# A change to a kernel

A Trainium2 kernel in raw Bass. Each change is traced through the code before it is run; then its result is given, and at the end why.

## The inputs

The reference program's inputs, by name, type and shape:

~~~text
L0_attn_x: float32 [4, 1024, 512]
L0_attn_norm1_w: float32 [512]
L0_attn_wq: float32 [512, 256]
L0_attn_wk: float32 [512, 256]
L0_attn_wv: float32 [512, 512]
L0_attn_w_ig: float32 [512, 8]
L0_attn_b_ig: float32 [8]
L0_attn_w_fg: float32 [512, 8]
L0_attn_b_fg: float32 [8]
L0_attn_w_og: float32 [512, 512]
L0_attn_mh_w: float32 [512]
L0_attn_w_out: float32 [512, 512]
L0_attn_norm2_w: float32 [512]
L0_attn_w_gate: float32 [512, 2048]
L0_attn_w_up: float32 [512, 2048]
L0_attn_w_down: float32 [2048, 512]
L0_ffn_lut: float32 [16]
L0_ffn_gate_idx: int32 [1376, 512]
L0_ffn_up_idx: int32 [1376, 512]
L0_ffn_down_idx: int32 [512, 1376]
~~~

## The kernel

This version passes the check below. Parts that the changes do not touch are left out, as marked.

~~~python
import concourse.bass as bass
from concourse import mybir
from contextlib import ExitStack
import numpy as np
P = 128
D = 512
KT = D // P
H = 8
DQ = 32
DV = 64
VS = DV + 1
G = 2
HG = H // G
BATCH, SEQ = 4, 1024
TOK = 512
NB = TOK // P
HALVES = SEQ // TOK
FF, INTER, LUT = 2048, 1376, 16
NF = -(-INTER // P)
NFP = 12
NM = FF // P
# ... lines 22 to 79 left out
    def __init__(self, sem, per_pass, names, credit=0, ahead=0):
        self.sem, self.per_pass, self.names, self.credit, self.ahead = sem, per_pass, names, credit, ahead
# ... lines 82 to 84 left out
        b, half = at
# ... lines 86 to 93 left out
    def __init__(self, sem, per_pass, names, early, credit=0):
# ... lines 95 to 103 left out
class Tiles:
    def __init__(self, sems, per_pass, done):
        self.gate = Steps(sems["pe_gate"], per_pass, ["done"], credit=done)
        self.up = Steps(sems["pe_up"], per_pass, ["done"], credit=2 + done)
        self.down = Steps(sems["pe_down"], per_pass, ["done"], credit=2 + done)
        self.tanh = Steps(sems["act_tanh"], per_pass, ["done"], credit=done)
        self.hid = Steps(sems["act_hid"], per_pass, ["hi"], credit=done)
        self.gated = Steps(sems["vec_gate"], per_pass, ["done"], credit=1 + done)
        self.hm = Steps(sems["vec_hm"], per_pass, ["done"], credit=1 + done)
        self.low = Steps(sems["pool_hid"], per_pass, ["lo"], credit=1 + done)
def program(nc, x, w_attn, w_gates, norm1, b_gates, mh_w, norm2, w_mlp, lut, idx, out):
# ... lines 115 to 117 left out
    with ctx:
        def sb(name, shape, dt=f32):
            return ctx.enter_context(nc.sbuf_tensor(name, shape, dt))
        def sem(name):
            return ctx.enter_context(nc.semaphore(name))
# ... lines 123 to 130 left out
        WQ = [sb(f"qk_w_{s}", [P, KT, D], f32r) for s in ("hi", "lo")]
        with nc.sbuf_tensor("look_w", [P, 16, D], f32) as look_w:
# ... lines 133 to 135 left out
        WVO = [sb(f"vo_w_{s}", [P, 2, KT, D], f32r) for s in ("hi", "lo")]
        WO = [sb(f"out_w_{s}", [P, KT, D], f32r) for s in ("hi", "lo")]
# ... lines 138 to 142 left out
        with nc.sbuf_tensor("first_rows", [P, 12, D], f32) as first_rows:
            pass
        W3 = sb("gud", [P, 2, 3, 2, D], f32r)
        XN = [sb(f"xn_{i}", [P, NB, D]) for i in range(2)]
        XH = [[sb(f"act{i}_{s}", [P, KT, TOK], f32r) for s in ("hi", "lo")] for i in range(2)]
        th = sb("th", [P, TOK])
        hm = sb("hm", [P, TOK])
# ... lines 150 to 155 stand in the diff
        va = sb("va", [P, NB * H * VS + P - VS])
        qbd = sb("qbd", [P, HG, P])
        ar = sb("ar", [P, HG, P])
# ... lines 159 to 173 left out
        tf = sb("tf", [P, NB, H])
        ef = sb("ef", [P, NB, H])
        st6 = sb("st6", [P, NB, 6])
# ... lines 177 to 182 stand in the diff
        rh = sb("rh", [P, H])
        ident = sb("ident", [P, P])
        maskd = sb("maskd", [P, P])
# ... lines 186 to 195 left out
        def og(half):
            return XN[1 - half]
        def rows(at):
            o = first_rows[:, 8:12, :] if here(at, SECOND) else XN[1 - at[1]]
# ... lines 200 to 214 left out
        to = [th, hm]
        ix = raw_gu[:, 0, :].rearrange("p (a n) -> p a n", a=2).bitcast(i32)
        yz = raw_gu[:, 1, :].rearrange("p (a n) -> p a n", a=2)
        xn_first = first_rows[:, 0:NB, :]
        ar2, ex2, ct2, qbd2 = [first_rows[:, NB + i, :].rearrange("p (h n) -> p h n", h=HG) for i in range(4)]
        rest = [look_w[:, i * NB:(i + 1) * NB, :] for i in range(4)]
# ... lines 221 to 226 left out
        ACC = [ctx.enter_context(nc.psum_tensor(f"acc{i}", [P, D], f32)) for i in range(NB)]
# ... lines 228 to 235 left out
        ld_dn = [sem(f"ld_dn{i}") for i in range(2)]
# ... lines 237 to 270 left out
        vec_w = sem("vec_w")
# ... lines 272 to 290 left out
        act_qkT = Steps(sem("act_qkT"), NB, ["part", "done"])
        act_v = Steps(sem("act_v"), NB, ["done"])
        act_o = Steps(sem("act_o"), NB, ["done"])
# ... lines 294 to 299 stand in the diff
        vec_o = Steps(sem("vec_o"), NB, ["done"])
        vec_qkT = Steps(sem("vec_qkT"), NB, ["lo"], credit=-NB)
        vec_unit = FirstAhead(sem("vec_unit"), UNITS, ["weights", "before", "heads", "update", "state"], 1)
        vec_norm = Steps(sem("vec_norm"), NB, ["size", "floor", "inverse", "divided", "squares", "sums", "mean", "scaled", "gated"])
        vec_hoT = Steps(sem("vec_hoT"), NB, ["lo"])
        vec_x1 = Steps(sem("vec_x1"), NB, ["x1", "stats", "mv", "ms", "ms2"])
# ... lines 306 to 316 stand in the diff
        pool_norm = Steps(sem("pool_norm"), NB, ["root"])
        pool_x1 = Steps(sem("pool_x1"), NB, ["root"])
        pool_ln = Steps(sem("pool_ln"), 1, ["root", "root1"], ahead=1)
        vec_rest = Steps(sem("vec_rest"), 2 * NB, ["done"], credit=1 - BATCH * HALVES * 2 * NB)
# ... lines 321 to 331 left out
        GHO = Tiles(tile_sems, NF, BATCH * HALVES * (NM - NF))
        POOL_CONSTS = 9
        IDENT_DONE = 3
        FIRST, SECOND, TAIL = (0, 0), (0, 1), (BATCH, 0)
        def here(at, place):
            return isinstance(at[0], int) and at == place
        def previous(at):
            return at[0], at[1] - 1
# ... lines 340 to 375 left out
        def raw_part(m):
            return raw_mlp[:, (0, 2, 1, 3)[m % 4], 0:3 * D].rearrange("p (g n) -> p g n", g=3)
        def pick(at, u, even, odd):
            return odd if here(at, FIRST) and u % 2 else even
        def xt_bank(at, i):
            return ACC[2 + i % 2] if here(at, FIRST) else (B, A, GB, UB)[i]
        def ho_bank(at, i):
            return B if not here(at, FIRST) else UB if i < NB - 1 else GB
        def pj_bank(at, n):
            return ACC[2 + n % 2] if here(at, SECOND) and n < 2 * NB else AB[n % 2]
        def chunk_stored(e, at, i):
            e.wait_ge(st_qk[i], at[0] * (HALVES * 32) + (at[1] * 32 + 32))
# ... lines 388 to 392 left out
        def stack_loaded(at, u):
            return at[0] * (HALVES * NB * 96) + ((at[1] - 1) * NB + u // 2 + 1) * 96
        def max_loaded(at, j):
            return at[0] * (HALVES * NB * 8) + (at[1] * NB // 2 + j // 2 + 1) * 16
        def raw_w(kind, k):
            return XN[1][:, k, :] if kind == 1 else raw_gu[:, k // 2, (k % 2) * D:(k % 2 + 1) * D]
        def w_part(s, kind):
            return WQ[s] if kind == 0 else WVO[s][:, kind - 1, :, :] if kind < 3 else WO[s]
        def loads(of, at, t):
            b, half = at
            if of is MLP:
                return b * (NM * 16) + ((half * NM + t) // 2 + 1) * 16
            done = BATCH * HALVES * (NM - NF) // 2
            return b * (NF * 16) + (done + (half * NF + t) // 2 + 1) * 16
        def slot(of, at, t):
            return (at[1] * (NM if of is MLP else NF) + t) % 2
        PRE = (0, -1)
        def tiles_left(e, steps, at):
            if not here(at, FIRST):
                e.wait_ge(steps.sem, steps.before(previous(at)))
        def wait(e, steps, at, k, name="done"):
            e.wait_ge(steps.sem, steps.of(at, k, name))
        block = ctx.enter_context(nc.Block())
        @block.sync
        def _(sp):
            sp.sem_inc(ld_x[0], 16)
            sp.sem_inc(st_w, 16)
            for i in range(NB):
                sp.sem_inc(st_qk[i], 32)
            for z in range(2):
                sp.sem_inc(st_out[z], 16)
                sp.sem_inc(ld_gu[z], 16 * NM // 2)
                sp.sem_inc(ld_dn[z], 16 * NM // 2)
            for i in (2, 3):
                sp.dma_start(XN[0][:, i, :], x[i * P:(i + 1) * P, :]).then_inc(ld_first[i], 16)
# ... lines 428 to 602 left out
            sp.dma_start(ghost_parts[NF - 1, pad:P, 4 * D:6 * D], va[pad:P, 0:2 * D]).then_inc(st_pad, 16)
            sp.wait_ge(ld_vo[0], 32 + 32 * HALVES * (BATCH - 1))
            sp.wait_ge(ld_vo[1], 32 * HALVES * (BATCH - 1))
            sp.wait_ge(st_xt, 32 * (BATCH * HALVES - 1))
            sp.wait_ge(st_x1, 16 * BATCH * HALVES)
            blocks = [(BATCH + n // HALVES, n % HALVES) for n in range(BATCH * HALVES)]
            for n, at in enumerate(blocks):
                half = at[1]
                for t in range(NF):
# ... lines 612 to 618 left out
                    if t in (1, 2) and n + 1 < len(blocks):
                        if t == 1 and n:
                            wait(sp, GHO.up, blocks[n - 1], NF - 1)
# ... lines 622 to 624 left out
                    if t == 3:
                        if n:
                            wait(sp, vec_out, blocks[n - 1], NB - 1)
                            sp.dma_start(rows_of(out, (n - 1) * TOK), rest[1 - half]).then_inc(st_out[1 - half], 16)
                        else:
                            wait(sp, vec_out, (BATCH, -1), NB - 1)
                            sp.dma_start(rows_of(mlp_rows, (BATCH * HALVES - 1) * TOK), XN[0][:]).then_inc(st_mlp[0], 16)
                    if t == 4:
                        sp.wait_ge(st_out[half], 16 * (n // 2 + 1))
                        sp.dma_start(rest[half], rows_of(x, n * TOK)).then_inc(ld_rest[0], 16)
                    if t == 5:
                        sp.wait_ge(vec_rest.sem, vec_rest.before(at))
                        sp.dma_start(rest[2], rows_of(x1_rows, n * TOK)).then_inc(ld_rest[1], 16)
                    if t == 6:
# ... lines 639 to 641 left out
                        sp.dma_start(rest[3], rows_of(mlp_rows, n * TOK)).then_inc(ld_rest[2], 16)
            last = blocks[-1]
            for i in range(NB):
                first = (BATCH * HALVES - 1) * TOK + i * P
                wait(sp, vec_out, last, i)
                sp.dma_start(out[first:first + P, :], rest[last[1]][:, i, :]).then_inc(st_out[last[1]], 16)
# ... lines 648 to 650 left out
        def _(pe):
            pe.sem_inc(pe_unit.sem, 1)
            pe.sem_inc(MLP.up.sem, 2)
            pe.sem_inc(MLP.down.sem, 2)
# ... lines 655 to 663 left out
            def toks(i):
                return slice(i * P, (i + 1) * P)
            def proj(at, n, begin=0, end=3 * KT):
                kind, i = n // NB, n % NB
                if begin:
# ... lines 669 to 675 stand in the diff
                    pass
                elif n < 2:
                    wait(pe, vec_xT, previous(at), NB - 2 + n, "lo")
                elif n < NB + 2:
                    wait(pe, act_qk, at, n - 2, "k")
                elif n < 2 * NB + 2:
                    wait(pe, act_v, at, n - 2 - NB)
                else:
# ... lines 684 to 689 stand in the diff
                    mm.then_inc((pe_qk, pe_v, pe_o)[kind].sem, 1)
            def transposes(dst, srcs, stage):
                for k, s in enumerate(srcs):
                    mm = pe.transpose(dst[:, k * P:(k + 1) * P], s, ident[:])
                mm.then_inc(stage.sem, 1)
            def q_k_T(at, i):
                wait(pe, act_qk, at, i, "k")
                if i:
                    wait(pe, act_qkT, at, i - 1, "done")
                    if not here(at, FIRST):
                        wait(pe, vec_qkT, at, i - 1, "lo")
# ... lines 701 to 704 left out
            def unit_1(at, u):
# ... lines 706 to 719 left out
                if u % 2 and u >= 3:
                    wait(pe, vec_hoT, at, u // 2 - 1, "lo")
# ... lines 722 to 743 left out
            def ho_T(at, i):
# ... lines 745 to 749 left out
                elif i < NB - 1:
                    wait(pe, vec_hoT, at, i - 1, "lo")
                else:
                    wait(pe, act_qkT, SECOND, NB - 1, "done")
                    wait(pe, vec_qkT, SECOND, NB - 1, "lo")
                f = hn[:, :, :].rearrange("p h d -> p (h d)")
                transposes(ho_bank(at, i), [f[:, k * P:(k + 1) * P] for k in range(KT)], pe_hoT)
            def out_proj(at, i):
                wait(pe, vec_hoT, at, NB - 1, "lo")
# ... lines 759 to 767 left out
                split((ACC[i] if here(at, FIRST) else AB[i % 2])[:], [pair(XH[at[1]], S_, k, toks(i)) for k in range(KT)],
                      [pair(WO, S_, k, S_) for k in range(KT)]).then_inc(pe_out.sem, 1)
            def h2_T(at, i):
# ... lines 771 to 774 left out
                    wait(pe, vec_x1, at, i + 2, "x1")
                else:
                    wait(pe, vec_h2S, at, i - 2, "scaled")
# ... lines 778 to 784 stand in the diff
                    if i >= 2:
                        wait(pe, vec_xT, at, i - 2, "lo")
                elif i < 2:
                    wait(pe, vec_h2S, at, i + 2, "scaled")
                else:
                    wait(pe, MLP.gated if i == 2 else MLP.hm, previous(at), NM - 1)
                transposes(xt_bank(at, i), [src[:, i, k * P:(k + 1) * P] for k in range(KT)], pe_xT)
            def gate(of, at, t, act, stage=None):
                z = slot(of, at, t)
                if of is MLP and here(at, FIRST):
                    pe.wait_ge(mlp_lo[0], t + 1)
                else:
                    pe.wait_ge(ld_gu[z], loads(of, at, t))
                if t == 0 and stage:
                    wait(pe, act_qkT, stage, NB - 1, "done")
                    wait(pe, vec_qkT, stage, NB - 1, "lo")
                else:
                    wait(pe, of.gated, at, t - 1)
                if t == 0:
                    if of is MLP:
                        wait(pe, vec_h2T, at, NB - 1, "lo")
                        if not stage:
                            wait(pe, vec_xT, at, NB - 1, "lo")
                    elif here(at, TAIL):
                        wait(pe, vec_xT, previous(at), NB - 1, "lo")
                    else:
                        n = (at[0] - BATCH) * HALVES + at[1]
                        pe.wait_ge(ld_xt[n % 2], 32 * ((n + 1) // 2))
                    pe.sem_inc(pe_passed, 1)
                split(GB[:], [(W3[:, z, 0, 0, toks(k)], W3[:, z, 0, 1, toks(k)]) for k in range(KT)],
                      [pair(act, S_, k, S_) for k in range(KT)]).then_inc(of.gate.sem, 1)
            def up(of, at, t, act, stage=None):
                z = slot(of, at, t)
                if t == 0 and stage:
                    wait(pe, vec_rows, stage, 0, "factors")
                else:
# ... lines 821 to 826 stand in the diff
                    pe.wait_ge(vec_out.sem, vec_out.before(at))
                    if here(at, FIRST):
                        wait(pe, vec_h2S, at, NB - 1, "scaled")
                if of is MLP and here(at, FIRST):
                    pe.wait_ge(mlp_lo[1], t + 1)
                else:
                    pe.wait_ge(ld_dn[z], loads(of, at, t))
                wait(pe, of.hid, at, t, "hi")
                for i in range(NB):
                    for n in range(2):
                        pe.matmul(ACC[i][:], HH[0][:, toks(i)], W3[:, z, 2, n, :], start=t == 0 and n == 0, stop=False)
                wait(pe, of.low, at, t, "lo")
                for i in range(NB):
                    mm = pe.matmul(ACC[i][:], HH[1][:, toks(i)], W3[:, z, 2, 0, :], start=False, stop=t == last)
                mm.then_inc(of.down.sem, 1)
# ... lines 842 to 853 stand in the diff
                wait(pe, act_gates, at, 0, "logits")
                pe.sem_inc(pe_passed, 1)
                for i in range(NB):
                    mm = pe.transpose(UB[:, i * 4 * H:(i + 1) * 4 * H], gts(at)[:, toks(i)], ident[0:4 * H, 0:4 * H])
                mm.then_inc(pe_gates.sem, 1)
            def gate_rows(at):
                wait(pe, act_gates, at, 0, "log")
                if here(at, SECOND):
                    wait(pe, vec_hoT, FIRST, NB - 2, "lo")
                pe.sem_inc(pe_passed, 1)
                for i in range(NB):
                    mm = pe.transpose(UB[0:40, toks(i)], gt[:, i, :], ident[:])
                mm.then_inc(pe_gates.sem, 1)
            def factors(at):
                wait(pe, act_gates, at, 0, "exps")
                wait(pe, vec_rows, at, 0, "a")
                pe.sem_inc(pe_passed, 1)
# ... lines 871 to 978 left out
            for b in range(1, BATCH):
                for half in range(HALVES):
# ... lines 981 to 984 left out
            for n in range(BATCH * HALVES):
                at = (BATCH + n // HALVES, n % HALVES)
                for t in range(NF):
                    gate(GHO, at, t, XH[at[1]])
                    up(GHO, at, t, XH[at[1]])
# ... lines 990 to 996 stand in the diff
                wait(act, pe_xT, at, i)
                if not here(at, PRE) and not here(at, FIRST):
                    wait(act, MLP.up, previous(at), NM - 1)
                act.activation(XH[1 - at[1] % 2][0][:, :, i * P:(i + 1) * P], xt_bank(at, i)[:].rearrange("p (k n) -> p k n", k=KT),
                               ACT.Copy).then_inc(act_xT.sem, 1)
            def tanh(of, at, t, stage=None):
# ... lines 1003 to 1005 left out
                act.wait_ge(of.hm.sem, of.hm.of(at, t, "done") - 1)
                act.activation(th[:], GB[:], ACT.Tanh, scale=0.5).then_inc(of.tanh.sem, 1)
            def hid(of, at, t):
# ... lines 1009 to 1014 stand in the diff
                act.wait_ge(ld_const, 16 * 4)
                act.wait_ge(ld_wg, 16)
                for k in range(KT):
                    act.activation(WG[:, k, 0, :], raw_dn[:, k * 2 * H:(k + 1) * 2 * H], ACT.Copy, scale=n1[:, k:k + 1])\
                        .then_inc(act_w, 1)
            def weights_hi(kind):
                for k in range(KT):
                    if kind == 1:
                        act.wait_ge(ld_wv[k // 2], 16)
                    else:
                        act.wait_ge(ld_wr[k // 2], (16, 0, 32, 48)[kind])
                    if kind < 3:
                        act.activation(w_part(0, kind)[:, k, :], raw_w(kind, k), ACT.Copy, scale=n1[:, k:k + 1]).then_inc(act_w, 1)
                    else:
                        act.activation(w_part(0, kind)[:, k, :], raw_w(kind, k), ACT.Copy).then_inc(act_w, 1)
            def mlp_hi_(m, part):
                z = m % 2
                act.wait_ge(ld_mlp[m % 4], 16 * (m // 4 + 1))
                if m >= 2:
                    act.wait_ge((st_gu, st_dn)[part][z], 16 * (m // 2))
                    wait(act, (MLP.up, MLP.down)[part], FIRST, m - 2)
                kinds = slice(2, 3) if part else slice(0, 2)
                act.activation(W3[:, z, kinds, 0, :], raw_part(m)[:, kinds, :], ACT.Copy).then_inc(mlp_hi[part], 1)
# ... lines 1038 to 1047 left out
            def look_step(at, n, what):
# ... lines 1049 to 1070 left out
                else:
# ... lines 1072 to 1075 left out
                    ins = act.activation(level_of(n, what), bit0(), ACT.Identity, bias=lt[:, 2 * what:2 * what + 1],
                                         scale=ld[:, what:what + 1])
                ins.then_inc(look_act, 1)
                if what == "z" and n + 1 < (LEFT if here(at, TAIL) else PER_PAIR):
                    if n:
                        act.wait_ge(look_act, in_act(at, n - 1, "m3"))
                        act.wait_ge(look_b0, count(at, PER_PAIR, n))
                        act.sem_inc(act_passed, 1)
                    load_idx(at, n + 1)
            def upper(at, n):
                act.wait_ge(look_vec, in_vec(at, n, STEPS_V))
                if n > span_of(look_kind(at))[0]:
                    pair_stored(act, at, n - 1)
                act.activation(pair[:, 0, :].bitcast(f32r), level_of(n, 2), ACT.Copy).then_inc(ghost_hi, 1)
# ... lines 1090 to 1098 stand in the diff
                wait(act, pe_gates, at, 0, "logits")
                if here(at, SECOND):
                    wait(act, vec_o, FIRST, NB - 1)
                act.activation(gts(at)[:, :], UB[0:4 * H, :], ACT.Copy).then_inc(act_gates.sem, 1)
            def gate_logs(at):
                wait(act, vec_rows, at, 0, "biased")
                act.activation(gt[:, :, 0:H], gn2[:, :, 0:H], ACT.Tanh, scale=1 / CAP).then_inc(act_gates.sem, 1)
                act.activation(tf[:, :, :], gn2[:, :, H:], ACT.Tanh, scale=1 / CAP).then_inc(act_gates.sem, 1)
                wait(act, act_gates, at, 0, "tanh_f")
                act.activation(ef[:, :, :], tf[:, :, :], ACT.Exp, scale=-CAP).then_inc(act_gates.sem, 1)
                wait(act, act_gates, at, 0, "exp")
                act.activation(gt[:, :, 32:40], ef[:, :, :], ACT.Ln, bias=1.0).then_inc(act_gates.sem, 1)
            def gate_rows(at):
                wait(act, pe_gates, at, 0, "rows")
                if here(at, FIRST):
                    act.wait_ge(vec_w, 3 * KT)
# ... lines 1115 to 1118 left out
                act.activation(rows(at)[1], UB[32:40, :], ACT.Copy).then_inc(act_gates.sem, 1)
            def exps(at):
# ... lines 1121 to 1123 left out
                act.activation(rwe[96:96 + H, :], rows(at)[2], ACT.Copy).then_inc(act_gates.sem, 1)
# ... lines 1125 to 1128 left out
            def load_max(at, j):
                if j == 0:
                    act.wait_ge(st_max, at[0] * (HALVES * 16) + (at[1] * 16 + 16))
# ... lines 1132 to 1135 left out
            def qk(at, i):
# ... lines 1137 to 1143 left out
                act.activation(qn(at, i), bank[:, 0:H * DQ], ACT.Copy, scale=R1[:, 1, i:i + 1]).then_inc(act_qk.sem, 1)
                act.activation(kn_(at)[:, i, :], bank[:, H * DQ:], ACT.Copy, scale=R1[:, 0, i:i + 1]).then_inc(act_qk.sem, 1)
            def qkT_(at, i):
                wait(act, pe_qkT, at, i)
                both = GB[:, :].rearrange("p (z g n) -> p z g n", z=2, g=G)
                if here(at, FIRST):
                    for z in range(2):
                        act.activation(qkT_first[:, z, :, i * P:(i + 1) * P], both[:, z], ACT.Copy).then_inc(act_qkT.sem, 1)
# ... lines 1152 to 1154 left out
                act.activation(part_rows(at, i)[0], GB[:], ACT.Copy).then_inc(act_qkT.sem, 1)
                act.activation(qT[:, :, i * P:(i + 1) * P], both[:, 0], ACT.Copy).then_inc(act_qkT.sem, 1)
            def store_qk(at, i):
                if here(at, FIRST):
                    return
                wait(act, vec_qkT, at, i, "lo")
# ... lines 1161 to 1163 left out
            def v(at, i):
# ... lines 1165 to 1167 left out
                act.activation(va_(at)[:, i * H * VS:(i + 1) * H * VS].rearrange("p (h d) -> p h d", h=H)[:, :, 0:DV],
                               pj_bank(at, NB + i)[:].rearrange("p (h d) -> p h d", h=H), ACT.Copy,
                               scale=r1[at[1]][:, 0, i:i + 1]).then_inc(act_v.sem, 1)
# ... lines 1171 to 1216 left out
            def qbd_(at, u):
# ... lines 1218 to 1221 left out
                for h in range(HG):
                    act.activation(pick(at, u, qbd, qbd2)[:, h, :], qkT_first[:, 0, g, j * P:(j + 1) * P], ACT.Copy,
                                   scale=bdm[:, h:h + 1]).then_inc(act_qbd.sem, 1)
            def unit(at, u):
# ... lines 1226 to 1234 left out
                for h in range(HG):
                    ins = act.activation(pick(at, u, ex, ex2)[:, h, :], mq[:, j % 2, g * HG + h, :], ACT.Exp,
                                         bias=rn[:, c + h:c + h + 1], scale=-1.0)
# ... lines 1238 to 1242 left out
            def units_first():
# ... lines 1244 to 1284 left out
                for i in range(NB):
# ... lines 1286 to 1288 left out
                    act.activation(XH[0][0][:, :, i * P:(i + 1) * P], ct[:, :, :] if i % 2 else qbd[:, :, :],
                                   ACT.Copy).then_inc(act_h2T.sem, 1)
# ... lines 1291 to 1295 left out
            def tiles(at):
                mb = previous(at)
                stage = None if here(at, TAIL) else at
                def h2_T(i):
                    wait(act, vec_h2S, at, i, "scaled")
                    wait(act, pe_out, at, i)
                    act.activation(XH[at[1]][0][:, :, i * P:(i + 1) * P], ct[:, :, :] if i % 2 else qbd[:, :, :],
                                   ACT.Copy).then_inc(act_h2T.sem, 1)
                for t in range(NM):
# ... lines 1305 to 1322 left out
                    if looks(at) and not stage:
                        if t == 0:
                            act.wait_ge(ld_vo[0], 32 + 32 * HALVES * (BATCH - 1))
                            act.wait_ge(ld_vo[1], 32 * HALVES * (BATCH - 1))
# ... lines 1327 to 1335 left out
                if stage:
                    for i in range(NB):
                        x_T(at, i)
                hid(MLP, mb, NM - 1)
# ... lines 1340 to 1342 left out
            for b in range(1, BATCH):
                for half in range(HALVES):
# ... lines 1345 to 1349 left out
            tiles(TAIL)
            for n in range(BATCH * HALVES):
# ... lines 1352 to 1358 stand in the diff
                dve.sem_inc(steps.sem, 1)
            def ln_stats(at, xs, par, loads):
                if not here(at, PRE):
                    dve.wait_ge(ld_x[par], loads)
                for i in range(NB):
                    if here(at, PRE):
                        dve.wait_ge(ld_first[i], 16)
                    dve.bn_stats(st6[:, i, :], xs[:, i, :]).then_inc(vec_ln.sem, 1)
                wait(dve, vec_ln, at, 0, f"stats{NB - 1}")
                dve.sem_inc(vec_passed, 1)
                for i in range(NB):
                    dve.bn_aggr(mv[:, i, :], st6[:, i, :]).then_inc(vec_ln.sem, 1)
# ... lines 1371 to 1386 stand in the diff
            def gates_lo():
                for k in range(KT):
                    dve.wait_ge(act_w, k + 1)
                    dve.scalar_tensor_tensor(WG[:, k, 1, :], raw_dn[:, k * 2 * H:(k + 1) * 2 * H], n1[:, k:k + 1],
                                             WG[:, k, 0, :].bitcast(f32), ALU.mult, ALU.subtract).then_inc(vec_w, 1)
            def weights_lo(kind, ks=range(KT)):
                for k in ks:
                    dve.wait_ge(act_w, (kind + 1) * KT + k + 1)
                    dve.scalar_tensor_tensor(w_part(1, kind)[:, k, :], raw_w(kind, k), n1[:, k:k + 1],
# ... lines 1396 to 1415 stand in the diff
            def const(ins):
                nonlocal n
                n += 1
                ins.then_inc(vec_const, 1)
            const(dve.tensor_reduce(bdm[:], ident[:].rearrange("p (h d) -> p h d", h=HG), AX.X, ALU.add))
            const(dve.tensor_copy(rep[:, :, :], ident[0:H, 0:H].unsqueeze(2).to_broadcast([H, H, DQ])))
            const(dve.tensor_scalar(mhb[:], mhb[:], 0.5, None, ALU.mult))
            const(dve.tensor_tensor(ld[:], lt[:, 1::2], lt[:, 0::2], ALU.subtract))
            weights_lo(1)
# ... lines 1425 to 1438 left out
            def choose(at, n, q):
# ... lines 1440 to 1444 left out
                dve.sem_inc(vec_passed, 1)
                dve.copy_predicated(level_of(n, lower), mask_of(n, k).bitcast(i32), level_of(n, upper)).then_inc(look_vec, 1)
            def gated(of, at, t):
                wait(dve, of.tanh, at, t)
                dve.scalar_tensor_tensor(th[:], th[:], 1.0, GB[:], ALU.add, ALU.mult).then_inc(of.gated.sem, 1)
            def product(of, at, t):
                wait(dve, of.up, at, t)
                wait(dve, of.gated, at, t)
                dve.wait_ge(of.low.sem, of.low.of(at, t, "lo") - 1)
                dve.scalar_tensor_tensor(hm[:], th[:], 0.5, UB[:], ALU.mult, ALU.mult).then_inc(of.hm.sem, 1)
            def x1_(at, i):
# ... lines 1456 to 1461 left out
                wait(dve, vec_x1, at, i, "stats")
                dve.sem_inc(vec_passed, 1)
                dve.bn_aggr(mv[:, i, :], st6[:, i, :]).then_inc(vec_x1.sem, 1)
                wait(dve, vec_x1, at, i, "mv")
                dve.scalar_tensor_tensor(ve[:, i:i + 1], mv[:, i, 0:1], mv[:, i, 0:1], mv[:, i, 1:2],
                                         ALU.mult, ALU.add).then_inc(vec_x1.sem, 1)
                wait(dve, vec_x1, at, i, "ms")
                dve.tensor_scalar(ve[:, i:i + 1], ve[:, i:i + 1], EPS_RMS, None, ALU.add).then_inc(vec_x1.sem, 1)
            def h2_(at, i):
                wait(dve, pool_x1, at, i, "root")
                if i == 3 and not here(at, FIRST):
                    wait(dve, pe_h2T, at, 0)
                dve.tensor_scalar((h2_rows0 if here(at, FIRST) else h2_rows)[i], XN[at[1]][:, i, :], rs[:, i:i + 1], None,
                                  ALU.mult).then_inc(vec_h2.sem, 1)
            def h2_scale(at, i):
                wait(dve, pe_h2T, at, i)
                if i >= 2:
                    wait(dve, act_h2T, at, i - 2, "hi")
                    wait(dve, vec_h2T, at, i - 2, "lo")
                dst = ct if i % 2 else qbd
                src = ACC[i] if here(at, FIRST) else AB[i % 2]
                dve.tensor_tensor(dst[:, :, :], src[:].rearrange("p (k n) -> p k n", k=KT),
                                  n2[:].unsqueeze(2).to_broadcast([P, KT, P]), ALU.mult).then_inc(vec_h2S.sem, 1)
# ... lines 1485 to 1528 left out
            def gate_factors(at):
# ... lines 1530 to 1537 left out
                row(at, "bound", dve.tensor_tensor(rw[64:64 + H, :], g_, mx[:, 1:], ALU.subtract))
# ... lines 1539 to 1542 left out
            def open_gate(at, i):
# ... lines 1544 to 1549 left out
                dve.scalar_tensor_tensor(og(at[1])[:, i, :], to[i % 2][:], 1.0, mhb[:], ALU.add, ALU.mult)\
                    .then_inc(vec_o.sem, 1)
            def qkT_lo(at, i):
                wait(dve, act_qkT, at, i, "done")
                high, low = part_rows(at, i)
                dve.tensor_tensor(low, GB[:], high.bitcast(f32), ALU.subtract).then_inc(vec_qkT.sem, 1)
# ... lines 1556 to 1563 stand in the diff
                    qkT_lo(at, 1)
                    dve.wait_ge(st_mlp[1 - at[1]], at[0] * 16)
                gate_sum(at)
# ... lines 1567 to 1572 left out
                if here(at, FIRST):
                    x_T(FIRST, 0)
                    x_T(FIRST, 1)
                row_factors(at)
                if here(at, FIRST):
                    x_T(FIRST, 2)
                    x_T(FIRST, 3)
# ... lines 1580 to 1587 left out
            def weights(at, u):
# ... lines 1589 to 1593 left out
                dve.tensor_tensor(pick(at, u, ct, ct2)[:, :, :],
                                  pick(at, u, B, ACC[1])[:].rearrange("p (h n) -> p h n", h=HG),
                                  pick(at, u, ex, ex2)[:, :, :], ALU.mult).then_inc(vec_unit.sem, 1)
            def unit_2(at, u):
# ... lines 1598 to 1601 left out
                dve.tensor_tensor(tt[:, :, :], pick(at, u, B, ACC[1])[:, 0:HG * VS].rearrange("p (h n) -> p h n", h=HG),
                                  factor(j, 0, g * HG, HG, VS), ALU.mult).then_inc(vec_unit.sem, 1)
                wait(dve, vec_unit, at, u, "before")
                dve.tensor_tensor(hr[:, g * HG:(g + 1) * HG, :],
                                  pick(at, u, A, ACC[0])[:].rearrange("p (h n) -> p h n", h=HG)[:, :, 0:VS],
                                  tt[:, :, :], ALU.add).then_inc(vec_unit.sem, 1)
            def unit_3(at, u):
# ... lines 1609 to 1612 left out
                dve.scalar_tensor_tensor(kvc[:, g, :], kvc[:, g, :], rn[:, c:c + 1], pick(at, u, A, ACC[0])[:, 0:VS],
                                         ALU.mult, ALU.add).then_inc(vec_unit.sem, 1)
                wait(dve, vec_unit, at, u, "update")
                dve.tensor_tensor(kv[:, g, :, :], kvc[:, g, :].unsqueeze(1).to_broadcast([P, HG, VS]),
                                  bdm[:].unsqueeze(2).to_broadcast([P, HG, VS]), ALU.mult).then_inc(vec_unit.sem, 1)
# ... lines 1618 to 1700 left out
            def tiles(at):
# ... lines 1702 to 1706 left out
                for t in range(NM):
# ... lines 1708 to 1728 left out
                    if not stage and t == 0:
                        dve.wait_ge(ld_vo[0], 32 + 32 * HALVES * (BATCH - 1))
                        dve.wait_ge(ld_vo[1], 32 * HALVES * (BATCH - 1))
# ... lines 1732 to 1755 left out
                    if looks(at) and t >= (UNITS if stage else 0):
                        look_up(at, steps_taken(look_kind(at), t))
                    if stage:
# ... lines 1759 to 1767 stand in the diff
                    x_T(at, i)
                wait(dve, MLP.down, mb, NM - 1)
                dve.wait_ge(st_x1, b * (16 * HALVES) + (16 * half + 16))
                for i in range(NB):
                    dve.tensor_copy(XN[half][:, i, :], ACC[i][:]).then_inc(vec_out.sem, 1)
            def add_ghosts(at):
                half = at[1] % 2
                wait(dve, GHO.down, at, NF - 1)
                wait(dve, vec_rest, at, 2 * NB - 1)
                for i in range(NB):
                    dve.tensor_tensor(rest[half][:, i, :], rest[half][:, i, :], ACC[i][:], ALU.add).then_inc(vec_out.sem, 1)
            ln_stats(FIRST, xn_first, 1, 16)
# ... lines 1780 to 1782 left out
            for b in range(1, BATCH):
                for half in range(HALVES):
# ... lines 1785 to 1789 left out
            for n in range(BATCH * HALVES):
                at = (BATCH + n // HALVES, n % HALVES)
                half = at[1]
                for t in range(NF):
                    gated(GHO, at, t)
                    product(GHO, at, t)
                    if t == 0 and n == 0:
                        wait(dve, MLP.down, (BATCH, -1), NM - 1)
                        for i in range(NB):
                            dve.tensor_copy(XN[0][:, i, :], ACC[i][:]).then_inc(vec_out.sem, 1)
                    elif t == 0:
                        add_ghosts(previous(at))
                    if t in (8, 9):
                        if t == 8:
                            for z in range(3):
                                dve.wait_ge(ld_rest[z], 16 * (n + 1))
                        for i in range(NB):
                            if t == 9:
# ... lines 1808 to 1814 stand in the diff
            def const(ins):
                nonlocal done
                done += 1
# ... lines 1818 to 1830 left out
            def root(dst, src, n, stage):
                pool.tensor_tensor(dst, src, half_pow[:, 0:n], ALU.pow).then_inc(stage.sem, 1)
            def ln_root(at):
                wait(pool, vec_ln, at, 0, "ve")
                root(rs[:], ve[:], NB, pool_ln)
            def ln_root1(at, par):
                wait(pool, vec_ln, at, 0, "ve1")
# ... lines 1838 to 1842 left out
            pool.sem_inc(MLP.low.sem, 1)
            def out_weights_lo():
                for z in range(2):
                    pool.wait_ge(act_w, 4 * KT + 2 * z + 2)
                    pool.tensor_tensor(WO[1][:, 2 * z:2 * z + 2, :].rearrange("p k n -> p (k n)"), raw_gu[:, z, :],
                                       WO[0][:, 2 * z:2 * z + 2, :].rearrange("p k n -> p (k n)").bitcast(f32),
                                       ALU.subtract).then_inc(pool_w, 1)
            def mlp_lo_(m, part):
                z = m % 2
                pool.wait_ge(mlp_hi[part], m + 1)
                for g in (2,) if part else (0, 1):
                    ins = pool.tensor_tensor(W3[:, z, g, 1, :], raw_part(m)[:, g, :], W3[:, z, g, 0, :].bitcast(f32),
                                             ALU.subtract)
                ins.then_inc(mlp_lo[part], 1)
            def lower(at, n):
                pool.wait_ge(ghost_hi, count(at, PER_PAIR, n + 1))
                pool.tensor_tensor(pair[:, 1, :].bitcast(f32r), level_of(n, 2), pair[:, 0, :], ALU.subtract)\
                    .then_inc(ghost_lo, 1)
            def x1_root(at, i):
                wait(pool, vec_x1, at, i, "ms2")
                root(rs[:, i:i + 1], ve[:, i:i + 1], 1, pool_x1)
# ... lines 1864 to 1869 stand in the diff
                                   ALU.add).then_inc(pool_mq.sem, 1)
            def vw_(at, u):
                j, g = u // G, u % G
# ... lines 1873 to 1880 left out
                pool.tensor_tensor(vw[:, u % 2, :, :], va_(at)[:, c:c + HG * VS].rearrange("p (h n) -> p h n", h=HG),
                                   rn[:, f:f + HG].unsqueeze(2).to_broadcast([P, HG, VS]), ALU.mult)\
                    .then_inc(pool_vw.sem, 1)
            def norm_root(at, j):
                wait(pool, vec_norm, at, j, "mean")
                root(rh[:], sm[:], H, pool_norm)
# ... lines 1887 to 1911 left out
            def tiles(at):
# ... lines 1913 to 1948 left out
                hid(MLP, mb, NM - 1)
            units_first()
            tiles(SECOND)
            for b in range(1, BATCH):
                for half in range(HALVES):
                    tiles((b, half))
            wait(pool, pe_unit, (BATCH, -1), UNITS - 1, "state")
# ... lines 1956 to 1963 stand in the diff
           L0_attn_w_down, L0_ffn_lut, L0_ffn_gate_idx, L0_ffn_up_idx, L0_ffn_down_idx):
    import concourse.bacc as bacc
# ... lines 1966 to 2001 left out
~~~

## The check

Each version is built for the chip and then run in the instruction-level simulator with its race detector on. The run must end, and the outputs must be finite and agree with the reference within bounds. A version can fail by a data race, a semaphore race, a deadlock, NaN or inf, wrong values, a read of memory that it has not written, or a refusal by the build. The simulator fills memory that was never written with NaN and refuses most reads of bytes that still belong to an earlier tile. The race detector takes semaphore waits and drains, with what follows from them, as order. Queue order serves between TensorE's matmuls and transposes, except in the row-tile case below; on another engine it does not order a compute instruction's write after an earlier compute instruction's read, whatever the distance. It also counts as data races, when nothing orders them, two engines on one PSUM bank and 32-partition quadrant, reads included; two matmuls from different row tiles of one tiling mode into one bank and quadrant; and two Pool instructions in which different Q7 cores both read or both write the same 16 partitions, the cores being counted from each operand's start partition. A wait on an engine's compute instruction covers its earlier compute instructions. Most reads of SBUF or PSUM bytes last written under another tensor's name are refused, padding included.

## Change 1, to the kernel above

~~~diff
--- before.py
+++ after.py
@@ -150,6 +150,7 @@
         with nc.sbuf_tensor("kn_first", [P, NB, H * DQ], f32) as kn_first:
             pass
         HH = [sb(f"hidden_{s}", [P, TOK], f32r) for s in ("hi", "lo")]
+        HL = [XH[0][s][:, 0, :] for s in range(2)]
         qT = sb("qT", [P, G, TOK])
         stack = sb("stack", [P, 2, 2, HG * P], f32r)
         kn = sb("kn", [P, NB, H * DQ])
@@ -177,6 +178,7 @@
         mv = sb("mv", [P, NB, 2])
         ve = sb("ve", [P, NB])
         rs = sb("rs", [P, NB])
+        shift = sb("shift", [P, NB // 2])
         r1 = [sb(f"r1_{i}", [P, 3, NB]) for i in range(2)]
         nm = sb("nm", [P, H])
         sm = sb("sm", [P, H])
@@ -294,6 +296,8 @@
         act_unit = Steps(sem("act_unit"), UNITS, ["exp"])
         act_hoT = Steps(sem("act_hoT"), NB, ["hi"])
         act_h2T = Steps(sem("act_h2T"), NB, ["hi"])
+        act_xn = sem("act_xn")
+        vec_shift = sem("vec_shift")
         act_xT = Steps(sem("act_xT"), NB, ["hi"], ahead=NB)
         ROWS = ["natural", "summed", "scaled", "biased", "m0", "g0", "cum", "a", "max", "inter", "keys", "bound", "carry", "factors"]
         vec_rows = Steps(sem("vec_rows"), 1, ROWS)
@@ -306,11 +310,12 @@
         vec_h2 = Steps(sem("vec_h2"), NB, ["done"])
         vec_h2S = Steps(sem("vec_h2S"), NB, ["scaled"])
         vec_h2T = Steps(sem("vec_h2T"), NB, ["lo"], credit=1)
-        LN = [f"stats{i}" for i in range(NB)] + [f"mv{i}" for i in range(NB)] + ["ve", "r2", "vr", "ve1"] \
-            + [f"xn{i}" for i in range(NB)] + ["r1q", "r1h"]
+        LN = [f"stats{i}" for i in range(NB)] + [f"mv{i}" for i in range(NB)] + ["ve"] \
+            + [f"xn{i}" for i in range(NB)] + ["r2", "vr", "ve1", "r1q", "r1h"]
         vec_ln = Steps(sem("vec_ln"), 1, LN, ahead=1)
         vec_xT = Steps(sem("vec_xT"), NB, ["lo"], ahead=NB)
         vec_out = Steps(sem("vec_out"), NB, ["done"], credit=1)
+        pe_last = sem("pe_last")
         pool_mq = Steps(sem("pool_mq"), NB, ["done"])
         act_qbd = Steps(sem("act_qbd"), UNITS, ["h0", "h1", "h2", "h3"])
         pool_vw = Steps(sem("pool_vw"), UNITS, ["done"])
@@ -669,7 +674,8 @@
                     pass
                 elif i == 0:
                     if here(at, FIRST):
-                        pe.wait_ge(vec_w, (kind + 2) * KT)
+                        if kind:
+                            pe.wait_ge(vec_w, (kind + 2) * KT)
                     elif kind and looks(at):
                         pe.wait_ge(ld_vo[kind - 1], at[0] * 64 + (32 * at[1] - 32))
                 if begin:
@@ -684,6 +690,8 @@
                     wait(pe, act_o, at, n - 2 - 2 * NB)
                 for c in range(begin, end):
                     k, (a, w) = c // 3, ((0, 0), (0, 1), (1, 0))[c % 3]
+                    if here(at, FIRST) and n == 0 and c % 3 == 0:
+                        pe.wait_ge(vec_w, KT + k + 1)
                     mm = pe.matmul(pj_bank(at, n)[:], XH[at[1]][a][:, k, toks(i)], w_part(w, kind)[:, k, :],
                                    start=c == 0, stop=c == 3 * KT - 1)
                 if end == 3 * KT:
@@ -778,7 +786,13 @@
                 f = (h2_rows0 if here(at, FIRST) else h2_rows)[i]
                 transposes(ACC[i] if here(at, FIRST) else AB[i % 2], [f[:, k * P:(k + 1) * P] for k in range(KT)], pe_h2T)
             def x_T(at, i, src):
-                wait(pe, vec_ln, at, 0, f"xn{i}")
+                if here(at, PRE):
+                    if i % 2:
+                        pe.wait_ge(act_xn, i // 2 + 1)
+                    else:
+                        wait(pe, vec_ln, at, 0, f"xn{i}")
+                else:
+                    wait(pe, vec_ln, at, 0, f"xn{i}")
                 if here(at, PRE):
                     pass
                 elif here(at, FIRST):
@@ -821,6 +835,15 @@
                     wait(pe, of.hm, at, t - 1)
                 split(UB[:], [(W3[:, z, 1, 0, toks(k)], W3[:, z, 1, 1, toks(k)]) for k in range(KT)],
                       [pair(act, S_, k, S_) for k in range(KT)]).then_inc(of.up.sem, 1)
+            def down_last(at):
+                z = slot(GHO, at, NF - 1)
+                pe.wait_ge(ld_dn[z], loads(GHO, at, NF - 1))
+                wait(pe, GHO.hid, at, NF - 1, "hi")
+                wait(pe, GHO.low, at, NF - 1, "lo")
+                for i in range(NB):
+                    for n in range(2):
+                        pe.matmul(ACC[i][:], HL[0][:, toks(i)], W3[:, z, 2, n, :], start=False, stop=False)
+                    pe.matmul(ACC[i][:], HL[1][:, toks(i)], W3[:, z, 2, 0, :], start=False, stop=True).then_inc(pe_last, 1)
             def down(of, at, t, last):
                 z = slot(of, at, t)
                 if t == 0:
@@ -842,12 +865,14 @@
             def gates(at):
                 if here(at, FIRST):
                     pe.wait_ge(vec_w, KT)
-                wait(pe, vec_xT, previous(at), NB - 1, "lo")
+                wait(pe, act_xT, previous(at), NB - 1, "hi")
                 tiles_left(pe, MLP.hm, at)
                 if here(at, SECOND):
                     wait(pe, vec_rows, FIRST, 0, "factors")
                 for k in range(KT):
                     pe.matmul(UB[0:4 * H, :], WG[:, k, :, :], XH[at[1]][0][:, k, :], start=k == 0, stop=False)
+                wait(pe, vec_xT, previous(at), NB - 1, "lo")
+                for k in range(KT):
                     mm = pe.matmul(UB[0:2 * H, :], WG[:, k, 0, :], XH[at[1]][1][:, k, :], start=False, stop=k == KT - 1)
                 mm.then_inc(pe_gates.sem, 1)
             def natural(at):
@@ -990,7 +1015,7 @@
                     of, place, k = behind
                     down(of, place, k, NM - 1 if of is MLP else NF - 1)
                     behind = (GHO, at, t)
-            down(GHO, at, NF - 1, NF - 1)
+            down_last(at)
         @block.scalar
         def _(act):
             def x_T(at, i):
@@ -1009,6 +1034,9 @@
                 wait(act, of.hm, at, t)
                 act.wait_ge(of.down.sem, of.down.of(at, t, "done") - 1)
                 act.activation(HH[0][:], hm[:], ACT.Copy).then_inc(of.hid.sem, 1)
+            def hid_last(at):
+                wait(act, GHO.hm, at, NF - 1)
+                act.activation(HL[0], hm[:], ACT.Copy).then_inc(GHO.hid.sem, 1)
             def load_idx(at, n):
                 act.dma_start(ix[:, n % 2, :], part_of(idx, at, n, D)).then_inc(ld_idx[n % 2], 16)
             def gates_hi():
@@ -1090,9 +1118,13 @@
             for i in (0, 1):
                 act.dma_start(XN[0][:, i, :], x[i * P:(i + 1) * P, :]).then_inc(ld_first[i], 16)
             gates_hi()
-            weights_hi(0)
+            act.wait_ge(vec_shift, 1)
+            for i in (1, 3):
+                act.activation(XN[0][:, i, :], XN[0][:, i, :], ACT.Identity, bias=shift[:, i // 2:i // 2 + 1],
+                               scale=rs[:, i:i + 1]).then_inc(act_xn, 1)
             for i in range(NB):
                 x_T(PRE, i)
+            weights_hi(0)
             weights_hi(1)
             act.wait_ge(vec_const, 4)
             def logits(at):
@@ -1352,7 +1384,10 @@
                 at = (BATCH + n // HALVES, n % HALVES)
                 for t in range(NF):
                     tanh(GHO, at, t)
-                    hid(GHO, at, t)
+                    if n == BATCH * HALVES - 1 and t == NF - 1:
+                        hid_last(at)
+                    else:
+                        hid(GHO, at, t)
         @block.vector
         def _(dve):
             for steps in (vec_out, vec_h2T, vec_rest, MLP.hm, MLP.gated):
@@ -1371,16 +1406,23 @@
                 wait(dve, vec_ln, at, 0, f"mv{NB - 1}")
                 dve.tensor_scalar(ve[:], mv[:, :, 1], EPS_LN, None, ALU.add).then_inc(vec_ln.sem, 1)
             def ln_square(at):
-                wait(dve, pool_ln, at, 0, "root")
                 dve.tensor_tensor(ve[:], rs[:], rs[:], ALU.mult).then_inc(vec_ln.sem, 1)
                 wait(dve, vec_ln, at, 0, "r2")
                 dve.tensor_tensor(ve[:], ve[:], mv[:, :, 1], ALU.mult).then_inc(vec_ln.sem, 1)
                 wait(dve, vec_ln, at, 0, "vr")
                 dve.tensor_scalar(ve[:], ve[:], EPS_RMS, None, ALU.add).then_inc(vec_ln.sem, 1)
-            def ln_apply(at, xs, par):
+            def ln_apply(at, xs):
+                wait(dve, pool_ln, at, 0, "root")
+                if here(at, PRE):
+                    dve.scalar_tensor_tensor(shift[:], mv[:, 1::2, 0], -1.0, rs[:, 1::2], ALU.mult, ALU.mult)\
+                        .then_inc(vec_shift, 1)
                 for i in range(NB):
+                    if here(at, PRE) and i % 2:
+                        dve.sem_inc(vec_ln.sem, 1)
+                        continue
                     dve.tensor_scalar(xs[:, i, :], xs[:, i, :], mv[:, i, 0:1], rs[:, i:i + 1], ALU.subtract, ALU.mult)\
                         .then_inc(vec_ln.sem, 1)
+            def ln_scales(at, par):
                 wait(dve, pool_ln, at, 0, "root1")
                 dve.tensor_scalar(r1[par][:, 1, :], r1[par][:, 0, :], QSCALE, None, ALU.mult).then_inc(vec_ln.sem, 1)
                 dve.tensor_scalar(r1[par][:, 2, :], r1[par][:, 0, :], 0.5, None, ALU.mult).then_inc(vec_ln.sem, 1)
@@ -1396,20 +1438,17 @@
                                              w_part(0, kind)[:, k, :].bitcast(f32), ALU.mult, ALU.subtract).then_inc(vec_w, 1)
             ln_stats(PRE, XN[0], 0, 16)
             dve.wait_ge(ld_const, 16 * 4)
+            ln_apply(PRE, XN[0])
             gates_lo()
             ln_square(PRE)
-            ln_apply(PRE, XN[0], 0)
             def x_T(at, i):
                 wait(dve, act_xT, at, i, "hi")
                 dve.tensor_tensor(XH[1 - at[1] % 2][1][:, :, i * P:(i + 1) * P], xt_bank(at, i)[:].rearrange("p (k n) -> p k n", k=KT),
                                   XH[1 - at[1] % 2][0][:, :, i * P:(i + 1) * P].bitcast(f32), ALU.subtract).then_inc(vec_xT.sem, 1)
-            x_T(PRE, 0)
-            weights_lo(0, [0])
-            x_T(PRE, 1)
-            weights_lo(0, [1])
-            x_T(PRE, 2)
-            x_T(PRE, 3)
-            weights_lo(0, [2, 3])
+            for i in range(NB):
+                x_T(PRE, i)
+            weights_lo(0)
+            ln_scales(PRE, 0)
             dve.wait_ge(pool_const, POOL_CONSTS)
             dve.wait_ge(ld_mh, 16)
             n = 0
@@ -1556,8 +1595,9 @@
             def front(at):
                 gate_sums(at)
                 if here(at, FIRST):
+                    ln_apply(FIRST, xn_first)
                     ln_square(FIRST)
-                    ln_apply(FIRST, xn_first, 1)
+                    ln_scales(FIRST, 1)
                     weights_lo(2)
                 else:
                     qkT_lo(at, 0)
@@ -1759,9 +1799,10 @@
                         if t == 11:
                             ln_stats(at, XN[1 - half], 1 - half, b * 16 + (16 + 16 * half))
                         if t == 12:
+                            ln_apply(at, XN[1 - half])
                             ln_square(at)
                         if t == 13:
-                            ln_apply(at, XN[1 - half], 1 - half)
+                            ln_scales(at, 1 - half)
                 if not stage:
                     return
                 for i in range(NB):
@@ -1808,7 +1849,10 @@
                                 wait(dve, vec_rest, at, i)
                             dve.tensor_tensor(rest[half][:, i, :], rest[half][:, i, :], rest[t - 6][:, i, :], ALU.add)\
                                 .then_inc(vec_rest.sem, 1)
-            add_ghosts(at)
+            wait(dve, vec_rest, at, 2 * NB - 1)
+            for i in range(NB):
+                dve.wait_ge(pe_last, i + 1)
+                dve.tensor_tensor(rest[half][:, i, :], rest[half][:, i, :], ACC[i][:], ALU.add).then_inc(vec_out.sem, 1)
         @block.gpsimd
         def _(pool):
             done = 0
@@ -1864,6 +1908,9 @@
             def hid(of, at, t):
                 wait(pool, of.hid, at, t, "hi")
                 pool.tensor_tensor(HH[1][:], hm[:], HH[0][:].bitcast(f32), ALU.subtract).then_inc(of.low.sem, 1)
+            def hid_last(at):
+                wait(pool, GHO.hid, at, NF - 1, "hi")
+                pool.tensor_tensor(HL[1], hm[:], HL[0].bitcast(f32), ALU.subtract).then_inc(GHO.low.sem, 1)
             def mq_(at, j):
                 pool.wait_ge(ld_max[j % 2], max_loaded(at, j))
                 pool.tensor_tensor(mq[:, j % 2, :, :], mq[:, j % 2, :, :], maskd[:].unsqueeze(1).to_broadcast([P, H, P]),
@@ -1956,8 +2003,12 @@
             pool.memset(va[:, 0:2 * D], 0.0).then_inc(pool_pad, 1)
             tiles(TAIL)
             for n in range(BATCH * HALVES):
+                at = (BATCH + n // HALVES, n % HALVES)
                 for t in range(NF):
-                    hid(GHO, (BATCH + n // HALVES, n % HALVES), t)
+                    if n == BATCH * HALVES - 1 and t == NF - 1:
+                        hid_last(at)
+                    else:
+                        hid(GHO, at, t)
 _INS = ["x", "w_attn", "w_gates", "norm1", "b_gates", "mh_w", "norm2", "w_mlp", "lut", "idx"]
 def kernel(L0_attn_x, L0_attn_norm1_w, L0_attn_wq, L0_attn_wk, L0_attn_wv, L0_attn_w_ig, L0_attn_b_ig, L0_attn_w_fg,
            L0_attn_b_fg, L0_attn_w_og, L0_attn_mh_w, L0_attn_w_out, L0_attn_norm2_w, L0_attn_w_gate, L0_attn_w_up,
~~~

### Trace

1. The hunks, in order.
   - `HL` aliases k-slice 0 of `XH[0][0]` and `XH[0][1]`, each [128, 512] f32r.
   - `shift` [P, 2] and the semaphores `act_xn`, `vec_shift`, `pe_last` are new.
   - `LN` is reordered, with `xn*` before `r2, vr, ve1`.
   - `proj` splits its `vec_w` wait per k for n = 0 of FIRST.
   - PE `x_T` at PRE waits `act_xn` for odd i.
   - `down_last`, `hid_last` (ACT, Pool) and a new final DVE add use `HL`, `ACC` and `pe_last`.
   - PE `gates` waits `act_xT` first and moves the `vec_xT` wait behind its first four matmuls into `UB`.
   - ACT normalises blocks 1 and 3 of `XN[0]`, and `weights_hi(0)` moves after `x_T`.
   - DVE splits out `ln_scales` and reorders PRE, FIRST and the t = 11 to 13 calls.

2. `HL` bytes. Does anything still read or load `XH[0]` when `hid_last` writes it? The last block has n = 7, at = (7, 1), so gate and up read `XH[1]`. Block n = 6 read `XH[0]`. `hid_last` on ACT waits `GHO.hm` at t = 10 of n = 7. That follows DVE `product`, which waits `GHO.up`, a later PE instruction than every read in n = 6, and a wait covers earlier instructions. Loads for a next block need `n + 1 < len(blocks)`, false at n = 7. The names are the same (`act0_hi`, `act0_lo`), and both slices are written before `down_last` reads them. This closes.

3. `down_last`. It waits hid "hi" and low "lo", then per i runs three matmuls into `ACC[i]` with start=False; the operands match `down` (HL[0] with n = 0 and 1, HL[1] with n = 0). `pe_last` reaches 1, 2, 3, 4. DVE waits i + 1 and reads `ACC[i]` while PE writes `ACC[i+1]`, a different bank. The `vec_rest` wait of `add_ghosts` is kept, and `vec_out` still rises by four. `hid_last` drops the `down` wait that protected `HH[0]`, and `HH[0]` is not written by it. No printed wait needs the lost `GHO.down` increment of the last tile, because only `add_ghosts(at)` used it there. This closes.

4. `LN` counts. New order: stats 1 to 4, mv 5 to 8, ve 9, xn0 to xn3 at 10 to 13, r2 14, vr 15, ve1 16, r1q 17, r1h 18. DVE at PRE issues stats, `ln_apply`, `gates_lo`, `ln_square`, then `ln_scales`; FIRST and t = 11 to 13 keep the same order. `ln_square` overwrites `ve` only after `ln_apply` waited the Pool "root", so the Pool read of `ve` is done. The totals agree.

5. ACT's share of the norm. `shift` = (mean × -1) × rs over columns 1 and 3; out = rs·x + shift equals (x − mean)·rs. The slices `mv[:, 1::2, 0]` and `rs[:, 1::2]` are both [128, 2]. ACT waits `vec_shift` ≥ 1, which covers `bn_stats` and, through DVE's wait on "root", the Pool write of `rs`. PE waits `act_xn` ≥ 1 for i = 1 and ≥ 2 for i = 3. The later Pool rewrite of `rs` for FIRST follows DVE's `x_T(PRE, i)`, which waited `act_xT`, later on ACT than these reads. This closes.

6. The odd placeholders: `dve.sem_inc(vec_ln.sem, 1)` for i = 1 and 3. Can PE's wait for xn0 (count 10) be met by the placeholder? The increment directly follows the `tensor_scalar` of block 0 with no wait on it. The Trainium skill's page "PSUM — Partial Sum Buffer" says that a sequencer-only increment waits only for earlier instructions to be dispatched, not for completion. On that reading the count can go 9 to 10 while block 0 is still being written, and the transpose reads it early. Whether `sem_inc` counts as an instruction covered in order by the detector is not shown. This remains a possible fault, of the semaphore kind.

7. Deadlock at PRE. ACT runs `gates_hi`, waits `vec_shift`, normalises, runs `x_T`, then `weights_hi(0)`. DVE emits `shift` in `ln_apply` before `gates_lo`, which needs only `act_w` 1 to 4 from `gates_hi`. `weights_lo(0)` waits `act_w` 5 to 8, after `x_T` on both engines. `act_w` order (gates, kind 0, kind 1) is unchanged, so no cycle is seen.

8. `proj` n = 0: for k = 0 to 3 it waits `vec_w` ≥ 5, 6, 7, 8 before the first matmul of that k. `weights_lo(0)` makes increments 5 to 8. For later n of kind 0 the PE order carries it. This closes.

9. `gates(FIRST)`. Who last used `UB`? `previous(FIRST)` is (0, -1), that is PRE. `xt_bank` for PRE gives `(B, A, GB, UB)[i]`, since only FIRST takes `ACC`. So transposed block 3 of PRE sits in `UB`. It is read twice: ACT copies it to `XH[0][0]` ("hi" of `act_xT`), then DVE `x_T(PRE, 3)` waits that same "hi" and reads `xt_bank(at, i)`, the whole of `UB`, to form the low part, incrementing `vec_xT` ("lo").

10. What now holds PE back before its first write to `UB`? The lines are `pe.wait_ge(vec_w, KT)`, `wait(pe, act_xT, previous(at), NB - 1, "hi")`, and `tiles_left`, which does nothing at FIRST. `vec_w` = 4 comes from `gates_lo`, issued on DVE before `x_T`, so it covers no read of `UB`. `act_xT` covers ACT's read, not DVE's. The four matmuls `pe.matmul(UB[0:4 * H, :], ..., start=k == 0, stop=False)` then write partitions 0 to 31, all 512 columns. The wait `vec_xT ... NB - 1, "lo"` comes only after them.

11. Both PE and DVE are therefore released by the same `act_xT` increment: PE writes quadrant 0 of `UB` while DVE reads it. The PSUM page states that two engines on one bank and quadrant at once raise a collision, and nothing orders the write after the read either. Could an earlier PE wait cover it? The printed waits on `vec_xT` at "lo" index 3 are in `proj` n = 1 and in `gates` itself; the call order of `gates(FIRST)` and `proj` is in left-out lines. The split inside `gates`, whose second half waits for that same value, would be idle if `proj` 1 came first, so gates appears to run first. The finding stands on the printed lines.

12. Weighing. The `UB` conflict in `gates(FIRST)` is present on any schedule where gates precede the first projections; even finite timing luck leaves it unordered for the detector. The placeholder increment of step 6 comes earlier in time but rests on how the increment is modelled. The expected first failure is a data race on the `UB` bank between PE's gate matmuls and DVE's `x_T(PRE, 3)`.

Verdict before the run: it fails with a data race (chance of passing: 9 in 100).

### Result

The version failed with a semaphore race.

~~~text
SemaphoreRace: PE (I-1773) waits for semaphore $204 vec_ln >= 10, which can be met by DVE (I-18861) (incremented it to 1), DVE (I-18863) (incremented it to 2), DVE (I-18865) (incremented it to 3), DVE (I-18867) (incremented it to 4), DVE (I-18870) (incremented it to 5), DVE (I-18871) (incremented it to 6), DVE (I-18872) (incremented it to 7), DVE (I-18873) (incremented it to 8), DVE (I-18875) (incremented it to 9), DVE (I-18879) (incremented it to 10) and also by DVE (I-18861) (incremented it to 1), DVE (I-18863) (incremented it to 2), DVE (I-18865) (incremented it to 3), DVE (I-18867) (incremented it to 4), DVE (I-18870) (incremented it to 5), DVE (I-18871) (incremented it to 6), DVE (I-18872) (incremented it to 7), DVE (I-18873) (incremented it to 8), DVE (I-18875) (incremented it to 9), DVE (I-18880) (incremented it to 11): on hardware the wait may pass after either.
~~~

## Trying a fix

Step 6 found this fault: I-18879 is block 0's `tensor_scalar` (10), I-18880 the placeholder (11), and PE's wait is `xn0`. Each placeholder must wait for the preceding block's count. Steps 9 to 11 find a second fault, mended too: `gates` needs "lo" before writing `UB`.

~~~diff
--- before.py
+++ after.py
@@ -866,5 +866,5 @@
                 if here(at, FIRST):
                     pe.wait_ge(vec_w, KT)
-                wait(pe, act_xT, previous(at), NB - 1, "hi")
+                wait(pe, vec_xT, previous(at), NB - 1, "lo")
                 tiles_left(pe, MLP.hm, at)
                 if here(at, SECOND):
@@ -872,5 +872,4 @@
                 for k in range(KT):
                     pe.matmul(UB[0:4 * H, :], WG[:, k, :, :], XH[at[1]][0][:, k, :], start=k == 0, stop=False)
-                wait(pe, vec_xT, previous(at), NB - 1, "lo")
                 for k in range(KT):
                     mm = pe.matmul(UB[0:2 * H, :], WG[:, k, 0, :], XH[at[1]][1][:, k, :], start=False, stop=k == KT - 1)
@@ -1419,4 +1418,5 @@
                 for i in range(NB):
                     if here(at, PRE) and i % 2:
+                        wait(dve, vec_ln, at, 0, f"xn{i - 1}")
                         dve.sem_inc(vec_ln.sem, 1)
                         continue
~~~

The placeholders now make 11 and 13 only after 10 and 12 have landed, so PE's waits for 10 and 12 have one meaning each. No total changes, and DVE waits only on its own earlier work, so no cycle arises. `gates` again follows DVE's last read of `UB`. The remaining risk is a fault in left-out users of the reordered counts or in the last tile, which the early stop may have hidden. Chance of passing: 72 in 100.

The patched version passed the check.

The run confirms that waits before both placeholders clear the reported fault; the patched version was not run on a chip. The `gates` hunk was never tested alone. It gives up the early first matmuls. "`gates` needs "lo" before writing `UB`" is too wide: at SECOND the previous transposes lie in `ACC`. A separate bank for PRE in `xt_bank` might be another place. "Each placeholder must wait" names one way. Moving the bare increments after both real ones would not be enough: they would still need a wait for those before them, and the count for xn2 would become 11.

## Why change 1 failed

A wait for a count needs one set of increments that can meet it; this comes from the message. The Trainium skill's PSUM page supports it: a sequencer-only increment waits for dispatch, not completion. A chip would therefore be exposed to stale reads of `XN[0]`, though that is not run. In the starting kernel every `xn` increment was attached to a `tensor_scalar`.

The trace in hindsight. Step 6 left the fault as "a possible fault", saying that whether `sem_inc` is ordered "is not shown". Step 12 ranked it below the `UB` conflict, although step 6 had already cited the page that supports it.

Neither fault needs particular timing to be reported, so the one whose wait comes first on the path to `gates` should have ranked first. Step 6 also missed that xn2 is exposed in the same way.

The `UB` conflict of steps 9 to 11 is named by no message and no run tested it alone. The patched version does not have it, because the `vec_xT` wait stands before the matmuls again. Step 11's list of the printed `vec_xT` waits at index 3 is incomplete: PE `gate` holds two more, `wait(pe, vec_xT, at, NB - 1, "lo")` and `wait(pe, vec_xT, previous(at), NB - 1, "lo")`. Both are for blocks after PRE, so the finding does not change.

To carry over. When an engine operation's increment is replaced by a bare `sem_inc` on the same semaphore, check, for each wait on an earlier count, that the bare increment is ordered after that wait or after the increments that it counts. A wait on the preceding operations gives the second order; with neither, the earlier count can be met by the wrong increment.
